# A change to a kernel

A Trainium2 kernel in Tile for eight cores. Each change is traced through the code before it is run; then its result is given, and at the end why.

## The inputs

From the reference program:

~~~python
kernel_name = 'mk_perceiver_d1_seqx_r4_138c11'
~~~

The reference program's inputs, by name, type and shape, before any split over the cores:

~~~text
x: bfloat16 [32, 64, 256]
ctx_1024: bfloat16 [32, 1601, 256]
L0_xattn_Wq: bfloat16 [256, 256]
L0_xattn_bq: bfloat16 [256]
L0_xattn_Wk: bfloat16 [256, 256]
L0_xattn_bk: bfloat16 [256]
L0_xattn_Wv: bfloat16 [256, 256]
L0_xattn_bv: bfloat16 [256]
L0_xattn_Wp: bfloat16 [256, 256]
L0_xattn_bp: bfloat16 [256]
L0_attn_attn_circuit_params: bfloat16 [16, 16]
L0_attn_ffn_circuit_params: bfloat16 [16]
L0_attn_w1: bfloat16 [1024, 16]
L0_attn_b1: bfloat16 [1024]
L0_attn_w2: bfloat16 [256, 1024]
L0_attn_b2: bfloat16 [256]
L0_attn_gamma1: bfloat16 [256]
L0_attn_beta1: bfloat16 [256]
L0_attn_gamma2: bfloat16 [256]
L0_attn_beta2: bfloat16 [256]
L0_ffn_sg: bfloat16 [704, 256]
L0_ffn_su: bfloat16 [704, 256]
L0_ffn_sd: bfloat16 [256, 704]
L0_ffn_rg: bfloat16 [7, 704, 256]
L0_ffn_ru: bfloat16 [7, 704, 256]
L0_ffn_rd: bfloat16 [7, 256, 704]
L0_ffn_wr: bfloat16 [7, 256]
L0_ffn_rb: bfloat16 [7]
~~~

## The kernel

This version passes the check below.

~~~python
import collections
import math
import ml_dtypes
import numpy as np
import concourse.bass as bass
from concourse import mybir
FP = mybir.dt.float32
BF = mybir.dt.bfloat16
HF = mybir.dt.float16
I32 = mybir.dt.int32
U32 = mybir.dt.uint32
AF = mybir.ActivationFunctionType
OP = mybir.AluOpType
AX = mybir.AxisListType
PSUM = bass.MemoryType.PSUM
NB = 4
NK = 1601
NKF = NB * NK
D = 256
E = 8
I = 704
EPS = 1e-5
MAGIC = 12582912.0
SIN_SCALE = -6.2831845
SIN_BIAS = 1.570796
INV_2PI = 1.0 / (2 * math.pi)
Z_LO = 1e-30
Z_HI = 1e30
SHARD = ("core_a", "core_b", "hbm")
def input_shard_spec():
    return {"x": (SHARD, None, None), "ctx_1024": (SHARD, None, None)}
def key_tiles():
    tiles = []
    for b in range(NB):
        for t in range(13):
            tiles.append((b, t, b * NK + t * 128, 128 if t < 12 else NK - 12 * 128))
    return tiles
def kernel(tc, ins, outs):
    nc = tc.nc
    x = ins["x"]
    ctx = ins["ctx_1024"]
    out = outs[0]
    Wq, Wk, Wv, Wp = (ins["L0_xattn_W" + c] for c in "qkvp")
    bq, bv, bp = (ins["L0_xattn_b" + c] for c in "qvp")
    eye = np.eye(128)
    mask4 = 4.0 * (np.arange(128)[:, None] // 16 == np.arange(8)[None, :])
    cb_np = eye.astype(ml_dtypes.bfloat16)
    ch_np = np.concatenate([eye, mask4], axis=1).astype(np.float16)
    cf_np = np.concatenate([eye, np.tile(np.arange(8)[None], (128, 1))], axis=1).astype(np.float32)
    ch_d = nc.inline_tensor(ch_np, name="const_hf")
    cb_d = nc.inline_tensor(cb_np, name="const_bf")
    cf_d = nc.inline_tensor(cf_np, name="const_fp")
    import contextlib
    with contextlib.ExitStack() as st:
        con = st.enter_context(tc.tile_pool(name="con", bufs=1))
        wk = st.enter_context(tc.tile_pool(name="wk", bufs=2))
        pp_s = st.enter_context(tc.tile_pool(name="pps", bufs=2, space=PSUM))
        pp_u = st.enter_context(tc.tile_pool(name="ppu", bufs=1, space=PSUM))
        pp = st.enter_context(tc.tile_pool(name="pp", bufs=3, space=PSUM))
        def PJ(dt=FP, n=512):
            return pp.tile([128, n], dt, tag="pj", name="pj")
        manual = {mybir.EngineType.PE, mybir.EngineType.Activation, mybir.EngineType.DVE, mybir.EngineType.Pool}
        st.enter_context(tc.manual_schedule(engines=manual))
        xt = con.tile([128, 2, D], BF, name="xt")
        nc.sync.dma_start(out=xt[:], in_=x[:, :, :].flatten().rearrange("(t p d) -> p t d", t=2, p=128))
        cb = con.tile([128, 128], BF, name="cb")
        nc.scalar.dma_start(out=cb[:], in_=cb_d[:, :])
        def load_sq(t, w, eng):
            eng.dma_start(out=t, in_=w[:, :].rearrange("(k p) c -> p k c", p=128))
            return t
        stage = [wk.tile([128, 1024], BF, name="PT", bufs=4)[:].rearrange("p (n k c) -> p n k c", n=2, k=2) for _ in range(2)]
        Wk_s = load_sq(stage[0][:, 0], Wk, nc.scalar)
        chc = con.tile([128, 136], HF, name="chc")
        nc.scalar.dma_start(out=chc[:], in_=ch_d[:, :])
        Wq_s = load_sq(stage[0][:, 1], Wq, nc.scalar)
        Wv_s = load_sq(stage[1][:, 0], Wv, nc.scalar)
        ident = cb[:, 0:128]
        identh = chc[:, 0:128]
        mask4c = chc[:, 128:136]
        def load_T(name, w):
            r, c = w.shape
            t = con.tile([128, c // 128, r], BF, name=name)
            nc.sync.dma_start_transpose(out=t[:], in_=w[:, :])
            return t
        bq_c = con.tile([128, 2], BF, name="bq_c")
        nc.scalar.dma_start(out=bq_c[:], in_=bq[:].rearrange("(k p) -> p k", p=128), allow_slow_non_contiguous=True)
        ctxf = ctx[:, :, :].flatten().rearrange("(n d) -> n d", d=D)
        ctxT = [wk.tile([128, 2, 1616], BF, name="ctxT", bufs=4) for b in range(NB)]
        coff = [0, 0, 0, 15]
        def load_ctx(b, lo, hi):
            r0 = b * NK - coff[b]
            nc.sync.dma_start_transpose(out=ctxT[b][:, :, lo:hi], in_=ctxf[r0 + lo : r0 + hi, :])
        load_ctx(0, 0, 400)
        load_ctx(0, 400, 1616)
        for b in range(1, NB):
            load_ctx(b, 0, 1616)
        Vp = con.tile([128, 52, 16, 17], HF, name="Vp")
        nc.vector.memset(Vp[:, :, :, 16:17], 1.0)
        halfpi = con.tile([128, 1], FP, name="halfpi")
        nc.gpsimd.memset(halfpi[:], SIN_BIAS)
        neghalf = con.tile([128, 1], FP, name="neghalf")
        nc.gpsimd.memset(neghalf[:], -0.5)
        ones_r = con.tile([1, 128], BF, name="ones_r")
        nc.gpsimd.memset(ones_r[:], 1.0)
        w2T = load_T("w2T", ins["L0_attn_w2"])
        GU = [con.tile([128, 2, 2 * I], BF, name=f"GU{e}") for e in range(6)]
        for e in range(2):
            t = wk.tile([128, 2, 1616], BF, name="ctxT", bufs=4)
            GU.append(t[:].rearrange("p k n -> p (k n)")[:, 0 : 4 * I].rearrange("p (k n) -> p k n", k=2))
        DT = con.tile([128, 6, E * D], BF, name="DT")
        rd = ins["L0_ffn_rd"][:, :, :].rearrange("e h i -> (e h) i")
        def load_down(e, f):
            nc.sync.dma_start_transpose(out=DT[:, 0:5, e * D : f * D], in_=rd[(e - 1) * D : (f - 1) * D, 0:640])
            nc.sync.dma_start_transpose(out=DT[:, 5:6, e * D : f * D], in_=rd[(e - 1) * D : (f - 1) * D, 576:704])
        for e in range(E):
            g = ins["L0_ffn_sg"][:, :] if e == 0 else ins["L0_ffn_rg"][e - 1]
            u = ins["L0_ffn_su"][:, :] if e == 0 else ins["L0_ffn_ru"][e - 1]
            nc.sync.dma_start_transpose(out=GU[e][:, :, 0:704], in_=g)
            nc.sync.dma_start_transpose(out=GU[e][:, :, 704:768], in_=u[640:704, :])
            nc.sync.dma_start_transpose(out=GU[e][:, :, 768:1408], in_=u[0:640, :])
            if e == 0:
                nc.sync.dma_start_transpose(out=DT[:, 0:5, 0:D], in_=ins["L0_ffn_sd"][:, 0:640])
                nc.sync.dma_start_transpose(out=DT[:, 5:6, 0:D], in_=ins["L0_ffn_sd"][:, 576:704])
            if e in (1, 4):
                load_down(e, 4 if e == 1 else 8)
        def transpose_to(dst, src, idn, eng, dt):
            ps = PJ(dt, 512 if dt == FP else 1024)
            k, m = src.shape
            nc.tensor.transpose(ps[:m, :k], src, idn[:k, :k])
            eng(dst, ps[:m, :k])
        vcopy = lambda o, i: nc.vector.tensor_copy(o, i)
        acopy = lambda o, i: nc.scalar.copy(o, i)
        def ln_stats(src, cycles=False):
            s6 = wk.tile([128, 6], FP, name="s6")
            nc.vector.bn_stats(out=s6[:], in_=src)
            mv = wk.tile([128, 2], FP, name="mv")
            nc.vector.bn_aggr(out=mv[:], in_=s6[:])
            ve = wk.tile([128, 1], FP, name="ve")
            nc.vector.tensor_scalar(
                out=ve[:], in0=mv[:, 1:2], scalar1=EPS, scalar2=4 * math.pi**2 if cycles else 1.0, op0=OP.add, op1=OP.mult
            )
            rs = wk.tile([128, 1], FP, name="rs")
            nc.gpsimd.tensor_tensor(out=rs[:], in0=ve[:], in1=neghalf[:], op=OP.pow)
            return mv, rs
        def normalize(dst, src, mv, rs):
            nc.vector.tensor_scalar(out=dst, in0=src, scalar1=mv[:, 0:1], scalar2=rs[:], op0=OP.subtract, op1=OP.mult)
        def square_T(name, src, eng):
            t = con.tile([128, 2, D], BF, name=name)
            ps = PJ(BF, 1024)
            for k in range(2):
                for ro in range(2):
                    nc.tensor.transpose(
                        ps[:, k * D + ro * 128 : k * D + (ro + 1) * 128], src[:, ro, k * 128 : (k + 1) * 128], ident
                    )
            eng(t[:].rearrange("p k r -> p (k r)"), ps[:, 0 : 2 * D])
            return t
        xnT = con.tile([128, 2, 256], HF, name="xnT")
        qT = con.tile([128, 2, 256], HF, name="qT")
        bq_f = con.tile([128, 2], FP, name="bq_f")
        Qbd = [con.tile([128, 2, 512], HF, name=f"Qbd{b}") for b in range(NB)]
        xs_ = [ln_stats(xt[:, tt, :]) for tt in range(2)]
        WkT = square_T("WkT", Wk_s, vcopy)
        WqT = square_T("WqT", Wq_s, acopy)
        def q_norm(tt):
            xn = wk.tile([128, D], HF, name="xn", bufs=1)
            normalize(xn[:], xt[:, tt, :], *xs_[tt])
            ps = PJ(HF, 1024)
            for k in range(2):
                nc.tensor.transpose(ps[:, k * 128 : (k + 1) * 128], xn[:, k * 128 : (k + 1) * 128], identh)
            nc.vector.tensor_copy(
                xnT[:, :, tt * 128 : (tt + 1) * 128], ps[:, 0:256].rearrange("p (k t) -> p k t", k=2)
            )
        def q_proj(tt, dc):
            ps = PJ()
            tk = slice(tt * 128, (tt + 1) * 128)
            for k in range(2):
                nc.tensor.matmul(
                    ps[:, 0:128], lhsT=WqT[:, k, dc * 128 : (dc + 1) * 128], rhs=xnT[:, k, tk],
                    start=k == 0, stop=k == 1,
                )
            if tt == 0:
                nc.vector.scalar_tensor_tensor(
                    out=Qbd[0][:, dc, :].rearrange("p (h q) -> p h q", h=8),
                    in0=ps[:, 0:64].unsqueeze(1).to_broadcast([128, 8, 64]), scalar=bq_f[:, dc : dc + 1],
                    in1=mask4c.unsqueeze(2).to_broadcast([128, 8, 64]), op0=OP.add, op1=OP.mult,
                )
            nc.vector.tensor_scalar(
                out=qT[:, dc, tk], in0=ps[:, 0:128], scalar1=bq_f[:, dc : dc + 1], scalar2=None, op0=OP.add
            )
        def q_blocks(b):
            for dc in range(2):
                nc.gpsimd.tensor_tensor(
                    out=Qbd[b][:, dc, :].rearrange("p (h q) -> p h q", h=8),
                    in0=qT[:, dc, b * 64 : (b + 1) * 64].unsqueeze(1).to_broadcast([128, 8, 64]),
                    in1=mask4c.unsqueeze(2).to_broadcast([128, 8, 64]),
                    op=OP.mult,
                )
        kT = con.tile([128, 2, 6404], HF, name="kT")
        tiles = key_tiles()
        Zall = con.tile([128, NB, 8], FP, name="Zall")
        x1 = con.tile([128, 2, D], FP, name="x1")
        OTs = {}
        Os = {}
        KC = [(0, 400), (400, 800), (800, 1200), (1200, 1601)]
        todo = collections.deque()
        for b in range(NB):
            for c in range(4):
                todo.append((b * NK + KC[c][0], 0, 4 * b + c))
        for i in range(0, 52, 2):
            todo.append((tiles[i][2], 1, i))
        todo = collections.deque(sorted(todo))
        def proj_k(j):
            b = j // 4
            lo, hi = KC[j % 4]
            o = coff[b]
            for dc in range(2):
                ps = PJ()
                for k in range(2):
                    nc.tensor.matmul(
                        ps[:, 0 : hi - lo], lhsT=WkT[:, k, dc * 128 : (dc + 1) * 128],
                        rhs=ctxT[b][:, k, o + lo : o + hi], start=k == 0, stop=k == 1,
                    )
                nc.vector.tensor_copy(kT[:, dc, b * NK + lo : b * NK + hi], ps[:, 0 : hi - lo])
        def proj_v(i):
            ps = PJ()
            for u in (i, i + 1):
                bb, _, off, m = tiles[u]
                off += coff[bb] - bb * NK
                for k in range(2):
                    nc.tensor.matmul(
                        ps[0:m, (u - i) * D : (u - i + 1) * D], lhsT=ctxT[bb][:, k, off : off + m], rhs=WvT[:, k, :],
                        start=k == 0, stop=k == 1,
                    )
            ms = [tiles[u][3] for u in (i, i + 1)]
            if ms[0] == ms[1]:
                nc.vector.tensor_copy(
                    Vp[0 : ms[0], i : i + 2, :, 0:16],
                    ps[0 : ms[0], 0 : 2 * D].rearrange("p (u h d) -> p u h d", u=2, h=16),
                )
            else:
                for u in range(2):
                    nc.vector.tensor_copy(
                        Vp[0 : ms[u], i + u, :, 0:16],
                        ps[0 : ms[u], u * D : (u + 1) * D].rearrange("p (h d) -> p h d", h=16),
                    )
        def project_until(key):
            while todo and todo[0][0] < key:
                _, kind, j = todo.popleft()
                (proj_v if kind else proj_k)(j)
        background = collections.deque()
        def advance():
            while background:
                try:
                    return next(background[0])
                except StopIteration:
                    background.popleft()
            return None
        def attention(safe, after_batch, project):
            U = None
            PT = {}
            def pv(i):
                nonlocal U
                b, t, off, m = tiles[i]
                if t == 0:
                    U = pp_u.tile([128, 512], FP, name="U")
                for hp in range(8):
                    nc.tensor.matmul(
                        U[:, hp * 34 : (hp + 1) * 34],
                        lhsT=PT[i][0:m, hp * 128 : (hp + 1) * 128],
                        rhs=Vp[0:m, i, 2 * hp : 2 * hp + 2, :].rearrange("p h d -> p (h d)"),
                        start=(t == 0 and hp == 0),
                        stop=t == 12,
                        skip_group_check=True,
                    )
                if t == 12:
                    normalise_heads(b, U)
                    after_batch(b)
            dg = None
            extra = 0
            for i in range(52):
                b, t, off, m = tiles[i]
                if safe and t == 0:
                    dg = row_max_shift(b)
                S = pp_s.tile([128, 1024], FP, name="S")
                for dc in range(2):
                    nc.tensor.matmul(
                        S[0:m, dc * 512 : (dc + 1) * 512], lhsT=kT[:, dc, off : off + m], rhs=Qbd[b][:, dc, :],
                        start=True, stop=not safe, skip_group_check=safe,
                    )
                    if safe:
                        for h4 in range(4):
                            hp = dc * 4 + h4
                            nc.tensor.matmul(
                                S[0:m, hp * 128 : (hp + 1) * 128], lhsT=ones_m[:, 0:m], rhs=dg[:, hp, :],
                                start=False, stop=True, skip_group_check=True,
                            )
                PT[i] = wk.tile([128, 1024], BF, name="PT", bufs=4)
                nc.scalar.activation(PT[i][0:m, :], S[0:m, :], AF.Exp)
                if project:
                    project_until(off + 128 * min(4, 2 + i // 4) + extra)
                if i > 0:
                    pv(i - 1)
                if advance() == "sin" and project:
                    extra += 256
                    project_until(off + 128 * 4 + extra)
            pv(51)
        proj_k(0)
        todo.popleft()
        q_norm(0)
        nc.vector.tensor_copy(bq_f[:], bq_c[:])
        q_proj(0, 0)
        q_proj(0, 1)
        WvT = square_T("WvT", Wv_s, acopy)
        q_norm(1)
        q_proj(1, 0)
        q_proj(1, 1)
        q_blocks(1)
        project_until(300)
        def row(name, v):
            t = con.tile([1, v.shape[0]], BF, name=name)
            nc.gpsimd.dma_start(out=t[:], in_=v[:].rearrange("(o n) -> o n", o=1))
            return t
        def bcast(name, v):
            t = con.tile([128, D], BF, name=name)
            nc.gpsimd.dma_start(out=t[:], in_=v[:].rearrange("(o n) -> o n", o=1).to_broadcast([128, D]))
            return t
        Wp_s = con.tile([128, 2, D], BF, name="Wp_s")
        load_sq(Wp_s[:], Wp, nc.gpsimd)
        bv_r = row("bv_r", bv)
        bp_r = row("bp_r", bp)
        w1_s = con.tile([128, 8, 16], BF, name="w1_s")
        nc.gpsimd.dma_start(out=w1_s[:], in_=ins["L0_attn_w1"][:, :].rearrange("(k p) c -> p k c", p=128))
        w1T = con.tile([17, 8, 128], BF, name="w1T")
        nc.gpsimd.dma_start(out=w1T[16:17, :, :], in_=ins["L0_attn_b1"][:].rearrange("(o k p) -> o k p", o=1, p=128))
        wr_s = con.tile([8, D], BF, name="wr_s")
        nc.gpsimd.dma_start(out=wr_s[0:7, :], in_=ins["L0_ffn_wr"][:, :])
        cf = con.tile([128, 136], FP, name="cf")
        nc.gpsimd.dma_start(out=cf[:], in_=cf_d[:, :])
        identf = cf[:, 0:128]
        iota = cf[:, 128:136]
        g1 = bcast("g1", ins["L0_attn_gamma1"])
        b1 = bcast("b1", ins["L0_attn_beta1"])
        g2 = bcast("g2", ins["L0_attn_gamma2"])
        b2 = bcast("b2", ins["L0_attn_beta2"])
        fb2_r = row("fb2_r", ins["L0_attn_b2"])
        rb_r = row("rb_r", ins["L0_ffn_rb"])
        WpT2 = con.tile([128, 2, D], BF, name="WpT2")
        Wpp = con.tile([128, 2, 2, 128], BF, name="Wpp")
        bvp = con.tile([1, 2, 128], BF, name="bvp")
        for k in range(2):
            nc.gpsimd.tensor_copy(
                Wpp[:, k].rearrange("p g (hp d) -> p g hp d", hp=8),
                Wp_s[:, k, :].rearrange("p (hp g d) -> p g hp d", hp=8, g=2),
            )
        nc.gpsimd.tensor_copy(
            bvp[:].rearrange("p g (hp d) -> p g hp d", hp=8), bv_r[:].rearrange("p (hp g d) -> p g hp d", hp=8, g=2)
        )
        wrT = con.tile([128, 2, 8], FP, name="wrT")
        br = con.tile([1, D], HF, name="br")
        def small_weights():
            for g in range(2):
                ps = PJ(BF, 1024)
                for ro in range(2):
                    nc.tensor.transpose(ps[:, ro * 128 : (ro + 1) * 128], Wpp[:, ro, g, :], ident)
                nc.vector.tensor_copy(WpT2[:, g, :], ps[:, 0:256])
                yield
            ps = PJ(BF, 1024)
            for k in range(8):
                nc.tensor.transpose(ps[0:16, k * 128 : (k + 1) * 128], w1_s[:, k, :], ident)
            yield
            nc.vector.tensor_copy(w1T[0:16].rearrange("p k f -> p (k f)"), ps[0:16, :])
            ps = PJ(BF, 1024)
            for k in range(2):
                nc.tensor.transpose(ps[:, k * 8 : k * 8 + 7], wr_s[0:7, k * 128 : (k + 1) * 128], ident[0:7, 0:7])
            nc.vector.tensor_copy(wrT[:, :, 0:7], ps[:, 0:16].rearrange("p (k e) -> p k e", k=2)[:, :, 0:7])
            ps = PJ()
            for g in range(2):
                nc.tensor.matmul(ps[:, g : g + 1], lhsT=bvp[:, g, :], rhs=ones_r[:, 0:1], start=True, stop=True)
            yield
            bv2 = con.tile([128, 2], BF, name="bv2")
            nc.vector.tensor_copy(bv2[:], ps[:, 0:2])
            yield
            ps = PJ()
            for g in range(2):
                nc.tensor.matmul(ps[0:1, 0:D], lhsT=bv2[:, g : g + 1], rhs=WpT2[:, g, :], start=g == 0, stop=g == 1)
            nc.vector.tensor_add(br[:], ps[0:1, 0:D], bp_r[:])
        def row_max_shift(b):
            dg = wk.tile([128, 8, 128], BF, name="dg", bufs=1)
            mx = wk.tile([128, 8, 4], FP, name="mx", bufs=1)
            nm = wk.tile([128, 8], BF, name="nm", bufs=1)
            for hp in range(8):
                for c in range(4):
                    a = b * NK + c * 512
                    e = min(a + 512, (b + 1) * NK)
                    ps = PJ()
                    nc.tensor.matmul(
                        ps[:, 0 : e - a], lhsT=Qbd[b][:, hp // 4, (hp % 4) * 128 : (hp % 4 + 1) * 128],
                        rhs=kT[:, hp // 4, a:e], start=True, stop=True,
                    )
                    nc.vector.reduce_max(out=mx[:, hp, c : c + 1], in_=ps[:, 0 : e - a], axis=AX.X)
            m1 = wk.tile([128, 8], FP, name="m1", bufs=1)
            nc.vector.reduce_max(out=m1[:], in_=mx[:], axis=AX.X)
            nc.vector.tensor_scalar(out=nm[:], in0=m1[:], scalar1=-1.0, scalar2=None, op0=OP.mult)
            for hp in range(8):
                nc.vector.tensor_scalar(out=dg[:, hp, :], in0=ident, scalar1=nm[:, hp : hp + 1], scalar2=None, op0=OP.mult)
            return dg
        def normalise_heads(b, U):
            Uv = U[:, 0:272].rearrange("p (hp g d) -> p hp g d", hp=8, g=2)
            O = wk.tile([128, 8, 16], HF, name="O")
            rz = wk.tile([128, 8], FP, name="rz")
            for g in range(2):
                s = slice(64 * g, 64 * g + 64)
                nc.vector.tensor_copy(Zall[s, b, :], Uv[s, :, g, 16])
            nc.vector.reciprocal(out=rz[:], in_=Zall[:, b, :])
            for g in range(2):
                s = slice(64 * g, 64 * g + 64)
                nc.vector.tensor_tensor(
                    out=O[s], in0=Uv[s, :, g, 0:16], in1=rz[s, :].unsqueeze(2).to_broadcast([64, 8, 16]), op=OP.mult
                )
            Os[b] = O
        def transpose_heads(b):
            OTs[b] = wk.tile([128, 128], HF, name="OT", bufs=3)
            transpose_to(OTs[b][:], Os[b][:].rearrange("p h d -> p (h d)"), identh, vcopy, HF)
            yield
        cpad = con.tile([128, 16, 17], FP, name="cpad")
        dpad = con.tile([128, 16, 17], FP, name="dpad")
        nc.gpsimd.memset(cpad[:, :, 0:1], 0.0)
        nc.gpsimd.memset(dpad[:], 0.0)
        nc.gpsimd.memset(dpad[:, :, 0:1], 1.0)
        g1c = con.tile([128, 16], FP, name="g1c")
        b1c = con.tile([128, 16], FP, name="b1c")
        nc.gpsimd.tensor_scalar(out=g1c[:], in0=g1[:, 0:16], scalar1=INV_2PI, scalar2=None, op0=OP.mult)
        nc.gpsimd.tensor_scalar(out=b1c[:], in0=b1[:, 0:16], scalar1=INV_2PI, scalar2=None, op0=OP.mult)
        h2T = con.tile([128, 2, 256], HF, name="h2T")
        Wt = con.tile([128, 2, 8], FP, name="Wt")
        def stt(out, in0, scalar, in1, op0, op1):
            nc.vector.scalar_tensor_tensor(out=out, in0=in0, scalar=scalar, in1=in1, op0=op0, op1=op1)
        def mid(tt):
            T = lambda name, n=D, dt=FP: wk.tile([128, n], dt, name=name, bufs=1)
            ps = PJ()
            for bb in range(2):
                b = 2 * tt + bb
                po = slice(64 * bb, 64 * bb + 64)
                nc.tensor.matmul(
                    ps[po, 0:D], lhsT=ident[:, po], rhs=xt[:, tt, :], start=True, stop=False
                )
                nc.tensor.matmul(ps[po, 0:D], lhsT=ones_r[:, 0:64], rhs=br[:], start=False, stop=False)
                for g in range(2):
                    nc.tensor.matmul(
                        ps[po, 0:D], lhsT=OTs[b][:, g * 64 : (g + 1) * 64], rhs=WpT2[:, g, :], start=False, stop=g == 1
                    )
            yield
            xx = x1[:, tt, :]
            mv, rs = ln_stats(ps[:, 0:D], cycles=True)
            yield
            h = T("h")
            normalize(h[:], ps[:, 0:D], mv, rs)
            m = T("m")
            nc.vector.tensor_scalar(out=m[:], in0=h[:], scalar1=0.25, scalar2=MAGIC, op0=OP.add, op1=OP.add)
            stt(m[:], m[:], MAGIC, h[:], OP.subtract, OP.subtract)
            nc.scalar.activation(
                cpad[:, :, 1:17], m[:].rearrange("p (g d) -> p g d", g=16), AF.Sin, bias=halfpi[:], scale=SIN_SCALE
            )
            yield
            nc.vector.tensor_copy(xx, ps[:, 0:D])
            nc.gpsimd.tensor_add(xx, xx, b2[:])
            yield "sin"
            cum = wk.tile([128, 16, 17], FP, name="cum", bufs=1)
            nc.vector.tensor_tensor_scan(
                out=cum[:].rearrange("p g d -> p (g d)"), data0=cpad[:].rearrange("p g d -> p (g d)"),
                data1=dpad[:].rearrange("p g d -> p (g d)"), initial=0.0, op0=OP.mult, op1=OP.add,
            )
            hv = h[:].rearrange("p (g d) -> p g d", g=16)
            stt(hv, hv, 2 * math.pi, cum[:, :, 1:17], OP.mult, OP.add)
            mv, rs = ln_stats(h[:])
            yield
            ya = wk.tile([128, 16], FP, name="ya")
            stt(ya[:], h[:, 0:16], mv[:, 0:1], g1c[:], OP.subtract, OP.mult)
            stt(ya[:], ya[:], rs[:], b1c[:], OP.mult, OP.add)
            wa = wk.tile([128, 16], FP, name="wa")
            nc.vector.tensor_scalar(out=wa[:], in0=ya[:], scalar1=0.25, scalar2=MAGIC, op0=OP.add, op1=OP.add)
            stt(wa[:], wa[:], MAGIC, ya[:], OP.subtract, OP.subtract)
            nc.scalar.activation(wa[:], wa[:], AF.Sin, bias=halfpi[:], scale=SIN_SCALE)
            y1 = T("y1")
            stt(y1[:], h[:], mv[:, 0:1], g1[:], OP.subtract, OP.mult)
            stt(y1[:], y1[:], rs[:], b1[:], OP.mult, OP.add)
            yield "sin"
            qf = wk.tile([128, 17], HF, name="qf")
            nc.gpsimd.memset(qf[:, 16:17], 1.0)
            nc.vector.tensor_tensor_scan(
                out=qf[:, 0:16], data0=wa[:], data1=dpad[:, 0, 1:17], initial=1.0, op0=OP.mult, op1=OP.add
            )
            yield
            qb = wk.tile([17, 128], HF, name="qb")
            transpose_to(qb[:], qf[:], identh, vcopy, HF)
            yield
            r = wk.tile([128, 8, 128], HF, name="r", bufs=1)
            phs = []
            for hf in range(2):
                phs.append(PJ())
                for k in range(4):
                    nc.tensor.matmul(
                        phs[hf][:, k * 128 : (k + 1) * 128], lhsT=w1T[:, hf * 4 + k, :], rhs=qb[:], start=True, stop=True
                    )
            rr = r[:].rearrange("p (f k) t -> p f (k t)", f=2)
            nc.vector.tensor_scalar(out=rr[:, 0], in0=phs[0][:], scalar1=0.0, scalar2=None, op0=OP.max)
            nc.scalar.activation(rr[:, 1], phs[1][:], AF.Relu)
            yield
            pf = PJ()
            nc.tensor.matmul(pf[:, 0:D], lhsT=ones_r[:], rhs=fb2_r[:], start=True, stop=False)
            for k in range(8):
                nc.tensor.matmul(pf[:, 0:D], lhsT=r[:, k, :], rhs=w2T[:, k, :], start=False, stop=k == 7)
            yield
            nc.vector.tensor_tensor(out=y1[:], in0=pf[:, 0:D], in1=y1[:], op=OP.add)
            mv, rs = ln_stats(y1[:])
            yield
            stt(y1[:], y1[:], mv[:, 0:1], g2[:], OP.subtract, OP.mult)
            stt(x1[:, tt, :], y1[:], rs[:], xx, OP.mult, OP.add)
            mv, rs = ln_stats(x1[:, tt, :])
            yield
            h2 = T("m")
            normalize(h2[:], x1[:, tt, :], mv, rs)
            yield
            pt = PJ()
            for k in range(2):
                nc.tensor.transpose(pt[:, k * 128 : (k + 1) * 128], h2[:, k * 128 : (k + 1) * 128], identf)
            pv_ = pt[:, 0:256].rearrange("p (k t) -> p k t", k=2)
            nc.vector.tensor_copy(h2T[:, :, tt * 128 : (tt + 1) * 128], pv_)
            h2Tf = wk.tile([128, 2, 128], FP, name="h2Tf", bufs=1)
            nc.vector.tensor_copy(h2Tf[:], pv_)
            yield
            pl = PJ()
            for k in range(2):
                nc.tensor.matmul(pl[:, 0:7], lhsT=h2Tf[:, k, :], rhs=wrT[:, k, 0:7], start=k == 0, stop=False)
            nc.tensor.matmul(pl[:, 0:7], lhsT=ones_r[:], rhs=rb_r[:], start=False, stop=True)
            yield
            L = wk.tile([128, 8], FP, name="L")
            nc.gpsimd.memset(L[:, 7:8], -3e38)
            nc.vector.tensor_copy(L[:, 0:7], pl[:, 0:7])
            m8 = wk.tile([128, 8], FP, name="m8")
            i8 = wk.tile([128, 8], U32, name="i8")
            nc.vector.max_with_indices(m8[:], i8[:], L[:])
            i8f = wk.tile([128, 2], FP, name="i8f")
            nc.vector.tensor_copy(i8f[:], i8[:, 0:2])
            df = wk.tile([128, 1], FP, name="df")
            nc.vector.tensor_tensor(out=df[:], in0=m8[:, 0:1], in1=m8[:, 1:2], op=OP.subtract)
            th = wk.tile([128, 1], FP, name="th")
            nc.scalar.activation(th[:], df[:], AF.Tanh, scale=0.5)
            yield
            ww = wk.tile([128, 2], FP, name="ww")
            nc.vector.tensor_scalar(out=ww[:, 0:1], in0=th[:], scalar1=0.5, scalar2=0.5, op0=OP.mult, op1=OP.add)
            nc.vector.tensor_scalar(out=ww[:, 1:2], in0=th[:], scalar1=-0.5, scalar2=0.5, op0=OP.mult, op1=OP.add)
            oh = wk.tile([128, 8], FP, name="oh")
            nc.vector.tensor_scalar(out=oh[:], in0=iota, scalar1=i8f[:, 0:1], scalar2=ww[:, 0:1], op0=OP.is_equal, op1=OP.mult)
            nc.vector.tensor_scalar(out=Wt[:, tt, :], in0=iota, scalar1=i8f[:, 1:2], scalar2=ww[:, 1:2], op0=OP.is_equal, op1=OP.mult)
            nc.vector.tensor_add(Wt[:, tt, :], Wt[:, tt, :], oh[:])
        sg = [con.tile([128, 768], BF, name=f"sg{i}") for i in range(3)]
        for t in sg:
            nc.gpsimd.memset(t[0:64, 640:768], 0.0)
        nmoe = [0]
        def moe(tt):
            acc = x1[:, tt, :]
            xs = h2T[:, :, tt * 128 : (tt + 1) * 128]
            def up(e, dst, c):
                for k in range(2):
                    nc.tensor.matmul(
                        dst, lhsT=GU[e][:, k, c * 128 : (c + 1) * 128], rhs=xs[:, k, :], start=k == 0, stop=k == 1
                    )
            def down(e, a):
                y = pp_u.tile([128, 512], FP, name="U")
                for c in range(6):
                    nc.tensor.matmul(
                        y[:, 0:D], lhsT=a[:, c, :], rhs=DT[:, c, e * D : (e + 1) * D], start=c == 0, stop=c == 5
                    )
                return y
            def combine(e, y):
                if e == 0:
                    nc.vector.tensor_tensor(out=acc, in0=y[:, 0:D], in1=acc, op=OP.add)
                else:
                    stt(acc if e < 7 else mine[:, tt, :], y[:, 0:D], Wt[:, tt, e - 1 : e], acc, OP.mult, OP.add)
            prev = y = None
            for e in range(E):
                S = pp_s.tile([128, 1024], FP, name="S")
                up(e, S[:, 768:896], 5)
                for c in range(5):
                    up(e, S[:, c * 128 : (c + 1) * 128], c)
                up(e, S[:, 640:768], 10)
                s = sg[nmoe[0] % 3]
                nmoe[0] += 1
                nc.scalar.activation(s[64:128, 640:768], S[0:64, 768:896], AF.Silu)
                nc.scalar.activation(s[:, 0:640], S[:, 0:640], AF.Silu)
                if y is not None:
                    combine(e - 2, y)
                yield
                P2 = PJ()
                for c in range(4):
                    up(e, P2[:, c * 128 : (c + 1) * 128], 6 + c)
                yield
                if prev is not None:
                    y = down(e - 1, prev)
                a = wk.tile([128, 6, 128], BF, name="a")
                av = a[:].rearrange("p k t -> p (k t)")
                nc.vector.tensor_tensor(out=av[:, 0:512], in0=P2[:], in1=s[:, 0:512], op=OP.mult)
                nc.vector.tensor_tensor(out=av[:, 512:768], in0=S[:, 640:896], in1=s[:, 512:768], op=OP.mult)
                prev = a
                yield
            combine(6, y)
            combine(7, down(7, prev))
        mine = con.tile([128, 2, D], BF, name="mine")
        every = con.tile([128, 2, 8, D], BF, name="every")
        def gather(tt):
            with tc.collective(replica_groups=[list(range(8))], shared_outs=[every[:, tt]], sems=1) as cc:
                (recv,) = cc.sems
                cc.remote_dma_broadcast_einops(every[:, tt], mine[:, tt, :], remote_sem=recv, repeat="R p f -> S p R f")
                cc.wait_inc(recv, 16, acquire=[every[:, tt]])
            ov = out[:, :, :].flatten().rearrange("(r t p d) -> t p r d", r=8, t=2, p=128)
            nc.sync.dma_start(out=ov[tt], in_=every[:, tt])
        def after(b):
            background.append(transpose_heads(b))
            if b == 0:
                background.append(small_weights())
            if b % 2 == 1:
                background.append(mid(b // 2))
        q_blocks(2)
        q_blocks(3)
        attention(False, after, True)
        filler = moe(0)
        while background:
            advance()
            next(filler, None)
        for _ in filler:
            pass
        gather(0)
        for _ in moe(1):
            pass
        gather(1)
~~~

## The check

Each version is built for the chip and then run in the instruction-level simulator with its race detector on. The run must end, and the outputs must be finite and agree with the reference within bounds. A version can fail by a data race, a semaphore race, a deadlock, NaN or inf, wrong values, a read of memory that it has not written, or a refusal by the build. The simulator fills memory that was never written with NaN and refuses most reads of bytes that still belong to an earlier tile. Tile gives a tile its slot at its first write; tiles of one tag take their slots in the order in which the code first writes them, while other ready work may be reordered; a deadlock over slots is found when the kernel is built.

## Change 1, to the kernel above

~~~diff
--- before.py
+++ after.py
@@ -54,9 +54,9 @@
     with contextlib.ExitStack() as st:
         con = st.enter_context(tc.tile_pool(name="con", bufs=1))
         wk = st.enter_context(tc.tile_pool(name="wk", bufs=2))
-        pp_s = st.enter_context(tc.tile_pool(name="pps", bufs=2, space=PSUM))
+        pp_s = st.enter_context(tc.tile_pool(name="pps", bufs=5, space=PSUM))
         pp_u = st.enter_context(tc.tile_pool(name="ppu", bufs=1, space=PSUM))
-        pp = st.enter_context(tc.tile_pool(name="pp", bufs=3, space=PSUM))
+        pp = st.enter_context(tc.tile_pool(name="pp", bufs=2, space=PSUM))
         def PJ(dt=FP, n=512):
             return pp.tile([128, n], dt, tag="pj", name="pj")
         manual = {mybir.EngineType.PE, mybir.EngineType.Activation, mybir.EngineType.DVE, mybir.EngineType.Pool}
@@ -68,12 +68,12 @@
         def load_sq(t, w, eng):
             eng.dma_start(out=t, in_=w[:, :].rearrange("(k p) c -> p k c", p=128))
             return t
-        stage = [wk.tile([128, 1024], BF, name="PT", bufs=4)[:].rearrange("p (n k c) -> p n k c", n=2, k=2) for _ in range(2)]
-        Wk_s = load_sq(stage[0][:, 0], Wk, nc.scalar)
+        def new_PT():
+            return wk.tile([128, 512], BF, name="PT", bufs=8)
+        stage = [new_PT()[:].rearrange("p (k c) -> p k c", k=2) for _ in range(3)]
+        Wk_s = load_sq(stage[0], Wk, nc.scalar)
         chc = con.tile([128, 136], HF, name="chc")
         nc.scalar.dma_start(out=chc[:], in_=ch_d[:, :])
-        Wq_s = load_sq(stage[0][:, 1], Wq, nc.scalar)
-        Wv_s = load_sq(stage[1][:, 0], Wv, nc.scalar)
         ident = cb[:, 0:128]
         identh = chc[:, 0:128]
         mask4c = chc[:, 128:136]
@@ -91,6 +91,8 @@
             r0 = b * NK - coff[b]
             nc.sync.dma_start_transpose(out=ctxT[b][:, :, lo:hi], in_=ctxf[r0 + lo : r0 + hi, :])
         load_ctx(0, 0, 400)
+        Wq_s = load_sq(stage[1], Wq, nc.sync)
+        Wv_s = load_sq(stage[2], Wv, nc.sync)
         load_ctx(0, 400, 1616)
         for b in range(1, NB):
             load_ctx(b, 0, 1616)
@@ -255,55 +257,61 @@
                 except StopIteration:
                     background.popleft()
             return None
-        def attention(safe, after_batch, project):
+        def pv_unit(PT, U, i, dc):
+            b, t, off, m = tiles[i]
+            for h4 in range(4):
+                hp = dc * 4 + h4
+                nc.tensor.matmul(
+                    U[:, hp * 34 : (hp + 1) * 34],
+                    lhsT=PT[0:m, h4 * 128 : (h4 + 1) * 128],
+                    rhs=Vp[0:m, i, 2 * hp : 2 * hp + 2, :].rearrange("p h d -> p (h d)"),
+                    start=(t == 0 and hp == 0),
+                    stop=t == 12,
+                    skip_group_check=True,
+                )
+        def attention(after_batch):
+            units = [(i, dc) for i in range(52) for dc in range(2)]
+            groups = [units[n : n + 3] for n in range(0, len(units), 3)]
             U = None
-            PT = {}
-            def pv(i):
+            extra = 0
+            def pv_group(done):
                 nonlocal U
-                b, t, off, m = tiles[i]
-                if t == 0:
-                    U = pp_u.tile([128, 512], FP, name="U")
-                for hp in range(8):
-                    nc.tensor.matmul(
-                        U[:, hp * 34 : (hp + 1) * 34],
-                        lhsT=PT[i][0:m, hp * 128 : (hp + 1) * 128],
-                        rhs=Vp[0:m, i, 2 * hp : 2 * hp + 2, :].rearrange("p h d -> p (h d)"),
-                        start=(t == 0 and hp == 0),
-                        stop=t == 12,
-                        skip_group_check=True,
-                    )
-                if t == 12:
-                    normalise_heads(b, U)
-                    after_batch(b)
-            dg = None
-            extra = 0
-            for i in range(52):
-                b, t, off, m = tiles[i]
-                if safe and t == 0:
-                    dg = row_max_shift(b)
-                S = pp_s.tile([128, 1024], FP, name="S")
-                for dc in range(2):
-                    nc.tensor.matmul(
-                        S[0:m, dc * 512 : (dc + 1) * 512], lhsT=kT[:, dc, off : off + m], rhs=Qbd[b][:, dc, :],
-                        start=True, stop=not safe, skip_group_check=safe,
-                    )
-                    if safe:
-                        for h4 in range(4):
-                            hp = dc * 4 + h4
-                            nc.tensor.matmul(
-                                S[0:m, hp * 128 : (hp + 1) * 128], lhsT=ones_m[:, 0:m], rhs=dg[:, hp, :],
-                                start=False, stop=True, skip_group_check=True,
-                            )
-                PT[i] = wk.tile([128, 1024], BF, name="PT", bufs=4)
-                nc.scalar.activation(PT[i][0:m, :], S[0:m, :], AF.Exp)
-                if project:
-                    project_until(off + 128 * min(4, 2 + i // 4) + extra)
-                if i > 0:
-                    pv(i - 1)
-                if advance() == "sin" and project:
-                    extra += 256
-                    project_until(off + 128 * 4 + extra)
-            pv(51)
+                for i, dc, PT in done:
+                    b, t = tiles[i][0:2]
+                    if t == 0 and dc == 0:
+                        U = pp_u.tile([128, 512], FP, name="U")
+                    pv_unit(PT, U, i, dc)
+                    if t == 12 and dc == 1:
+                        normalise_heads(b, U)
+                        after_batch(b)
+            done = []
+            for n, grp in enumerate(groups):
+                S = [pp_s.tile([128, 512], FP, name="S") for _ in grp]
+                for step in range(4):
+                    for u, (i, dc) in enumerate(grp):
+                        b, t, off, m = tiles[i]
+                        r = (step + u) % 4
+                        rows = slice(32 * r, 32 * r + 32)
+                        nc.tensor.matmul(
+                            S[u][0:m, r * 128 : (r + 1) * 128], lhsT=kT[rows, dc, off : off + m],
+                            rhs=Qbd[b][rows, dc, r * 128 : (r + 1) * 128], start=True, stop=True,
+                        )
+                now = []
+                for u, (i, dc) in enumerate(grp):
+                    m = tiles[i][3]
+                    PT = new_PT()
+                    nc.scalar.activation(PT[0:m, :], S[u][0:m, :], AF.Exp)
+                    now.append((i, dc, PT))
+                key = tiles[grp[-1][0]][2] + 128
+                project_until(key + min(384, 192 + 32 * n) + extra)
+                pv_group(done)
+                done = now
+                for _ in range(2 if n % 2 else 1):
+                    if advance() == "sin":
+                        extra += 256
+                        project_until(key + 384 + extra)
+                        break
+            pv_group(done)
         proj_k(0)
         todo.popleft()
         q_norm(0)
@@ -451,10 +459,15 @@
                     )
             yield
             xx = x1[:, tt, :]
-            mv, rs = ln_stats(ps[:, 0:D], cycles=True)
+            if tt == 0:
+                nc.vector.tensor_copy(xx, ps[:, 0:D])
+                src = xx
+            else:
+                src = ps[:, 0:D]
+            mv, rs = ln_stats(src, cycles=True)
             yield
             h = T("h")
-            normalize(h[:], ps[:, 0:D], mv, rs)
+            normalize(h[:], src, mv, rs)
             m = T("m")
             nc.vector.tensor_scalar(out=m[:], in0=h[:], scalar1=0.25, scalar2=MAGIC, op0=OP.add, op1=OP.add)
             stt(m[:], m[:], MAGIC, h[:], OP.subtract, OP.subtract)
@@ -462,7 +475,8 @@
                 cpad[:, :, 1:17], m[:].rearrange("p (g d) -> p g d", g=16), AF.Sin, bias=halfpi[:], scale=SIN_SCALE
             )
             yield
-            nc.vector.tensor_copy(xx, ps[:, 0:D])
+            if tt == 1:
+                nc.vector.tensor_copy(xx, src)
             nc.gpsimd.tensor_add(xx, xx, b2[:])
             yield "sin"
             cum = wk.tile([128, 16, 17], FP, name="cum", bufs=1)
@@ -580,19 +594,21 @@
                     stt(acc if e < 7 else mine[:, tt, :], y[:, 0:D], Wt[:, tt, e - 1 : e], acc, OP.mult, OP.add)
             prev = y = None
             for e in range(E):
-                S = pp_s.tile([128, 1024], FP, name="S")
-                up(e, S[:, 768:896], 5)
-                for c in range(5):
-                    up(e, S[:, c * 128 : (c + 1) * 128], c)
-                up(e, S[:, 640:768], 10)
+                A, B = [pp_s.tile([128, 512], FP, name="S") for _ in range(2)]
+                up(e, B[:, 256:384], 5)
+                up(e, B[:, 0:128], 4)
+                up(e, B[:, 128:256], 10)
+                for c in range(4):
+                    up(e, A[:, c * 128 : (c + 1) * 128], c)
                 s = sg[nmoe[0] % 3]
                 nmoe[0] += 1
-                nc.scalar.activation(s[64:128, 640:768], S[0:64, 768:896], AF.Silu)
-                nc.scalar.activation(s[:, 0:640], S[:, 0:640], AF.Silu)
+                nc.scalar.activation(s[64:128, 640:768], B[0:64, 256:384], AF.Silu)
+                nc.scalar.activation(s[:, 512:640], B[:, 0:128], AF.Silu)
+                nc.scalar.activation(s[:, 0:512], A[:], AF.Silu)
                 if y is not None:
                     combine(e - 2, y)
                 yield
-                P2 = PJ()
+                P2 = pp_s.tile([128, 512], FP, name="S")
                 for c in range(4):
                     up(e, P2[:, c * 128 : (c + 1) * 128], 6 + c)
                 yield
@@ -601,7 +617,7 @@
                 a = wk.tile([128, 6, 128], BF, name="a")
                 av = a[:].rearrange("p k t -> p (k t)")
                 nc.vector.tensor_tensor(out=av[:, 0:512], in0=P2[:], in1=s[:, 0:512], op=OP.mult)
-                nc.vector.tensor_tensor(out=av[:, 512:768], in0=S[:, 640:896], in1=s[:, 512:768], op=OP.mult)
+                nc.vector.tensor_tensor(out=av[:, 512:768], in0=B[:, 128:384], in1=s[:, 512:768], op=OP.mult)
                 prev = a
                 yield
             combine(6, y)
@@ -623,7 +639,7 @@
                 background.append(mid(b // 2))
         q_blocks(2)
         q_blocks(3)
-        attention(False, after, True)
+        attention(after)
         filler = moe(0)
         while background:
             advance()
~~~

### Trace

1. Hunks in order, without judgement.
 - PSUM pools: `pps` goes from 2 to 5 bufs, `pp` from 3 to 2, and `ppu` stays at 1.
 - `new_PT`: tag PT becomes [128,512] with 8 bufs, and three stage tiles hold Wk, Wq and Wv.
 - The Wq and Wv loads move to `nc.sync`, after the first context transpose.
 - `attention`: units (tile, dc) in groups of three, S one bank each, four K=32 matmuls per bank, new projection and `advance` pacing, and `pv_unit`. The `safe` branch goes.
 - `mid`: for tt 0 the sum is copied to `x1` at once; for tt 1 the copy stays late.
 - `moe`: S is split into A and B, and P2 takes tag S.
 - The call becomes `attention(after)`.

2. Banks. The old S was 4 KiB, two banks: 2·2+1+3 = 8. The new sum is 5·1+1+2 = 8. Every `PJ` is 512 fp32 or 1024 two-byte elements, which is one bank. PT was 4×2 KiB per partition and is now 8×1 KiB. Space is exactly unchanged in both memories.

3. Stage tiles. `new_PT()[:].rearrange("p (k c) -> p k c", k=2)` gives [128,2,256], the shape `load_sq` writes and `square_T` reads. `Wq_s` and `Wv_s` are assigned before `WqT` and `WvT` are built. A plain DMA beside transposes on the sync queue is harmless, since the only transposing stream is still sync. In tag PT the stages take three slots. Group 0 brings the total to six and group 1 to nine, so one stage slot is reused; all stages were read in the preamble.

4. Is the K=32 product the same sum? `mask4` keeps row p only in head p//16, and a head has 64 columns. Rows 32r..32r+31 are heads 2r and 2r+1, hence columns 128r..128r+127, exactly the slice taken. The omitted rows multiply zeros. Both operands start at partition 32r, one of 0/32/64/96, and the output starts at 0. For r=0..3 the whole 512 columns are written. With t=12, m=65: `S[u][0:m]` is written, Exp reads 0:65, and `pv_unit` reads 0:65.

5. Can two row tiles write one bank together? Tile gives PE pairs queue order only, and the Trainium skill's PSUM page says different row tiles must not access one bank at once. The order for three units, as (row, bank):
 - step 0: (0,0),(1,1),(2,2)
 - step 1: (1,0),(2,1),(3,2)
 - step 2: (2,0),(3,1),(0,2)
 - step 3: (3,0),(0,1),(1,2)

 The fourth matmul reuses row group 1, so it must follow the second matmul's pass through those rows. Matmuls start and end in program order by the TensorE page, so the first, which owns bank 0, is out before it. The sixth, (3,2), uses an idle row group. It starts after the fifth, which queues behind the third in row group 2, and the third is the earlier writer of bank 2. In step 2, (2,0) follows (2,1), which follows (1,0). (3,1) follows (3,2), which follows (2,1). (0,2) starts no earlier than (3,1), hence after (3,2). Step 3 repeats this.

6. The last group. There are 104 units: 34 groups of three and one of two. Two units give (0,0),(1,1),(1,0),(2,1),(2,0),(3,1),(3,0),(0,1). (1,0) sits behind (1,1), which ends after (0,0). (2,1) starts after (1,0), hence after (1,1). The rotation `r = (step + u) % 4` separates these too. All moving operands are 128 columns, so durations match.

7. Written bits. Each of the four matmuls has start and stop, and nothing accumulates in S, so clearing the bank's bits loses nothing. In U, `start=(t == 0 and hp == 0)` still comes first, and dc 0 precedes dc 1 in `units`. U for the next batch is created after `normalise_heads` of the previous one.

8. Slots of S in attention. Group n+1 needs three slots: two are free and one comes back after the first Exp of group n. Those Exps precede it in code and wait on nothing later. Live PT tiles are three `done` plus three `now`, against eight.

9. Does projection keep ahead? The preamble covers K to 400 and V tiles 0–3 (keys 0 and 256, below 300). n=0 ends in tile 1: key 256, bound 448, so the K chunk at 400 is done. n=1 ends in tile 2: key 384, bound 608, so V 4,5. Group 2 needs keys to 640 and K reaches 800. n=2: key 640, bound 896, adding V 6,7 and K 800–1200. From n=2 the margin is at least 256, and three units advance at most two tiles. At a batch end the 65-key tile makes the bound generous. V for `done` lies below `key`.

10. Two `pj` slots. Which tiles are held across a yield? `small_weights` holds one at w1, one at bvp. `mid` holds ps, pf, pt or pl singly. `phs` takes two at once with nothing else held, and both are read before the yield. A projection uses one at a time, and slots come from a free pool, so one held plus one circulating fits. For tt 1, ps is held longer, but `mid(1)` is queued in the final `pv_group`; only `moe(0)` runs beside it, and that now uses tag S.

11. Is `mid(0)` finished before `moe(0)` reads h2T, Wt and x1? Tile 25 dc 1 is unit 51, group 17, consumed at n=18. From there heads(1) takes one advance and `mid(0)` sixteen yields plus an end. Odd n gives two advances, and the two "sin" yields break at n=21 and n=23. The count reaches 10 at n=25, 13 at n=27, 16 at n=29 and 17 at n=30. The end falls at n=31, before 34. At b=0, n=9, `small_weights` needs about seven advances, with fourteen available by n=17.

12. `mid` change. For tt 0, `src = xx` is read by stats and normalize before the Pool add to `xx`; Tile tracks that write after read. Values are the same fp32 numbers.

13. `moe`. Chunk 4 is B 0:128, chunk 10 is 128:256, chunk 5 is 256:384. `B[:, 128:384]` times `s[:, 512:768]` matches the old `S[:, 640:896]`. A has chunks 0–3. B is written before A, but the slot comes at first write. Each expert uses three S tiles and the next A and B make five; P2 then needs one back, and all of the previous three have their last reads earlier in code. Bank sharing between Silu and DVE reads is serialized within the tile.

14. Removed names: `safe`, `dg` and `ones_m` have no remaining caller needing them. `U` is nonlocal to `pv_group`, and `extra` is used only in the loop.

15. Weighing: no certain fault appears. The riskiest new access is the row-tiled writes into one S bank, closed by `r = (step + u) % 4` with in-order matmuls; a stricter detector could still object as a data race. Next is the two-slot `pj`, closed by the early copy for tt 0 and P2's move. The forecast is a pass.

Verdict before the run: it passes the check (chance of passing: 82 in 100).

### Result

The version failed with a data race.

~~~text
concourse.bass_interp.WorkerRaceCondition: Worker process crashed during simulation: 1 (exit code 1), 2 (exit code 1), 3 (exit code 1), 4 (exit code 1), 5 (exit code 1), 6 (exit code 1), 7 (exit code 1), 8 (exit code 1)
Worker 1 raised bass_rust.PsumBankConflict: PSUM bank conflict (core 0): PE WRITE(S_340) and the earlier PE WRITE(S_340) both use PSUM bank 0, partitions 0-31, and nothing orders them: the earlier instruction is PE instruction #74 and engine PE is only synchronized with PE instructions through #56. PSUM collision: two Tensor Engine matmuls from different row tiles (stationary operands at SBUF partitions 0 and 32, tiling mode 32x128) write the same PSUM bank quadrant (partitions 0-127 and 0-127) without ordering. The PE array runs different row tiles of one tiling mode concurrently; on trn2 thi [cut]
Prior Instruction I-343 :  PE Matmult out=[dt.float32@S_340_set:[[512, 128], [1, 128]]] in=[dt.float16@Qbd0_186_set:[[1024, 32], [1, 128]], dt.float16@kT_220_set:[[12808, 32], [1, 128]]] start_tensor_calc=True stop_tensor_calc=True tile_size=(32, 128) tile_position=(0, 0) ldweights=False  layer=timed_kernel
Current Instruction I-346 :  PE Matmult out=[dt.float32@S_340_set+128:[[512, 128], [1, 128]]] in=[dt.float16@Qbd0_186_set+32896:[[1024, 32], [1, 128]], dt.float16@kT_220_set+409856:[[12808, 32], [1, 128]]] start_tensor_calc=True stop_tensor_calc=True tile_size=(32, 128) tile_position=(32, 0) ldweights=False  layer=timed_kernel
Prior Instruction Traceback:
File "kernel.py", line 642, in kernel
attention(after)
File "kernel.py", line 295, in attention
nc.tensor.matmul(
~~~

## Trying a fix

The message, cut after "on trn2 thi", names two PE writes of `S_340` in PSUM bank 0. I-343 is step 0, unit 0: row tile at partition 0. I-346 is step 1, unit 0: `+128`, row tile at partition 32 (32896 = 32·1024 + 128). PE is synchronized only through #56, and the earlier write is #74. The destination `S[u][0:m, r * 128 : (r + 1) * 128]` sends four row tiles into one bank. Step 5 trusts in-order starts and ends, but `r = (step + u) % 4` only spaces these writes; it waits for none, and Tile adds only queue order. A repair must keep a bank to one row tile until its Exp has read it. Indexing `S` by `r`, with units side by side, does so and keeps K=32 tiling; a K=128 product would drop it. `PT` must follow that layout. No other printed line slips likewise.

~~~diff
--- before.py
+++ after.py
@@ -258,5 +258,5 @@
                     background.popleft()
             return None
-        def pv_unit(PT, U, i, dc):
+        def pv_unit(PT, U, i, dc, u):
             b, t, off, m = tiles[i]
             for h4 in range(4):
@@ -264,5 +264,5 @@
                 nc.tensor.matmul(
                     U[:, hp * 34 : (hp + 1) * 34],
-                    lhsT=PT[0:m, h4 * 128 : (h4 + 1) * 128],
+                    lhsT=PT[h4][0:m, u * 128 : (u + 1) * 128],
                     rhs=Vp[0:m, i, 2 * hp : 2 * hp + 2, :].rearrange("p h d -> p (h d)"),
                     start=(t == 0 and hp == 0),
@@ -277,9 +277,9 @@
             def pv_group(done):
                 nonlocal U
-                for i, dc, PT in done:
+                for i, dc, u, PT in done:
                     b, t = tiles[i][0:2]
                     if t == 0 and dc == 0:
                         U = pp_u.tile([128, 512], FP, name="U")
-                    pv_unit(PT, U, i, dc)
+                    pv_unit(PT, U, i, dc, u)
                     if t == 12 and dc == 1:
                         normalise_heads(b, U)
@@ -287,5 +287,5 @@
             done = []
             for n, grp in enumerate(groups):
-                S = [pp_s.tile([128, 512], FP, name="S") for _ in grp]
+                S = [pp_s.tile([128, 512], FP, name="S") for _ in range(4)]
                 for step in range(4):
                     for u, (i, dc) in enumerate(grp):
@@ -294,13 +294,20 @@
                         rows = slice(32 * r, 32 * r + 32)
                         nc.tensor.matmul(
-                            S[u][0:m, r * 128 : (r + 1) * 128], lhsT=kT[rows, dc, off : off + m],
+                            S[r][0:m, u * 128 : (u + 1) * 128], lhsT=kT[rows, dc, off : off + m],
                             rhs=Qbd[b][rows, dc, r * 128 : (r + 1) * 128], start=True, stop=True,
                         )
-                now = []
-                for u, (i, dc) in enumerate(grp):
-                    m = tiles[i][3]
-                    PT = new_PT()
-                    nc.scalar.activation(PT[0:m, :], S[u][0:m, :], AF.Exp)
-                    now.append((i, dc, PT))
+                ms = [tiles[i][3] for i, dc in grp]
+                if min(ms) == max(ms):
+                    spans = [(0, len(grp))]
+                else:
+                    spans = [(u, u + 1) for u in range(len(grp))]
+                PT = []
+                for r in range(4):
+                    p = new_PT()
+                    for lo, hi in spans:
+                        m = ms[lo]
+                        nc.scalar.activation(p[0:m, lo * 128 : hi * 128], S[r][0:m, lo * 128 : hi * 128], AF.Exp)
+                    PT.append(p)
+                now = [(i, dc, u, PT) for u, (i, dc) in enumerate(grp)]
                 key = tiles[grp[-1][0]][2] + 128
                 project_until(key + min(384, 192 + 32 * n) + extra)
~~~

Each bank now receives one row tile, and its next tenant waits for the Exps, which waited for the matmuls. Four of five S slots serve a group. PT needs four `done` plus four `now`, exactly eight, with older readers earlier in code. Mixed groups of 65 and 128 keys read only written rows through `spans`. Group pacing is unchanged. The remaining risks are the tight slot counts and a later fault that this early stop hid. Chance of passing: 86 in 100.

The patched version passed the check.

The patched version passed; it was not run on a chip. The run bears out the cause, and the patch cures it: each bank keeps one row tile until its Exps have read it. "A repair must keep a bank to one row tile" is too strong, since a semaphore wait between row tiles would also order them. Given up: a group fills four S banks instead of three, leaving one spare bank instead of two. `spans` was not tested alone.

## Why change 1 failed

By the PSUM page, different row tiles may not access one bank at the same time, and software must order them; disjoint columns do not help. Before the change each matmul into S contracted all 128 partitions, so no S bank had two row tiles.

A chip is at risk too: that page measured error 1004 for such writes of at least 4 fp32 columns, and these have 128. Whether they overlap there was not run.

The trace in hindsight. Step 5 reached the place, quoted the rule, then argued it away: "The fourth matmul reuses row group 1, so it must follow the second matmul's pass". It took a reused row group as proof that every matmul before it had left its bank. The TensorE page says that the drain of one matmul overlaps the fill of the next, and that tiles in different row groups overlap. The spacing is therefore timing and not synchronization. The two rules that step 5 itself states, queue order only between PE pairs and no two row tiles in one bank at once, already decided it.

Step 6 repeats the error with "The rotation `r = (step + u) % 4` separates these too". Step 15 noticed that "a stricter detector could still object as a data race" and still closed the risk on the rotation. Step 10 lists `pt` among the tiles held across a yield, but `mid` copies it to `h2T` and `h2Tf` before the next yield; its conclusion that two `pj` slots fit is unaffected.

When K=32 matmuls are packed into row tiles, list for each PSUM bank quadrant which row tiles write it; two different ones of one tiling mode need a semaphore wait or an explicit drain between them, or separate banks or quadrants, and issue order or a rotation of the loop is not such an ordering.
